# A change to a kernel

A Trainium2 kernel in raw Bass. Each change is traced through the code before it is run; then its result is given, and at the end why.

## The inputs

From the reference program:

~~~python
kernel_name = 'mk_vit_tower_cls_d1_tok_img1024_r4_9b7a0b'
~~~

The reference program's inputs, by name, type and shape:

~~~text
x: float32 [32, 3, 96, 96]
cls_tok: float32 [1, 1, 256]
L0_tok_W: float32 [768, 256]
L0_tok_b: float32 [256]
L0_tok_cls_token: float32 [1, 1, 256]
L0_tok_pos_embedding: float32 [1, 37, 256]
L0_tok_gamma: float32 [256]
L0_tok_beta: float32 [256]
L0_attn_W_in: float32 [256, 256]
L0_attn_W_k: float32 [256, 256]
L0_attn_W_v: float32 [256, 256]
L0_attn_W_q: float32 [256, 256]
L0_attn_W_beta: float32 [256, 256]
L0_attn_b_beta: float32 [8, 32]
L0_attn_W_out: float32 [256, 256]
L0_ffn_wq: float32 [256, 256]
L0_ffn_wk: float32 [256, 256]
L0_ffn_wv: float32 [256, 256]
L0_ffn_wo: float32 [256, 256]
L0_ffn_w_router: float32 [256, 8]
L0_ffn_wg: float32 [8, 256, 704]
L0_ffn_wu: float32 [8, 256, 704]
L0_ffn_wd: float32 [8, 704, 256]
L0_ffn_g1: float32 [256]
L0_ffn_g2: float32 [256]
~~~

## The kernel

This version passes the check below. Parts that the changes do not touch are left out, as marked.

~~~python
from contextlib import ExitStack
import concourse.bass as bass
from concourse import mybir
from concourse.alu_op_type import AluOpType as ALU
ACT = mybir.ActivationFunctionType
AX = mybir.AxisListType
F32 = mybir.dt.float32
BF16 = mybir.dt.bfloat16
ds = bass.ds
P = 128
IMAGES = 32
PATCHES = 36
T = PATCHES + 2
E = 256
EC = E // P
DPATCH = 768
DC = DPATCH // P
PAIRS = IMAGES // 2
SLOT = 64
TOKENS = IMAGES * T
# ... lines 21 to 23 left out
CHUNK = B8 * T
HEADS, DH = 16, 16
HG = HEADS // EC
# ... lines 27 to 31 left out
EPS_LN = 1e-5
EPS_RMS = 1e-6
class Mem:
# ... lines 35 to 42 left out
    def sb(self, name, shape, dt=F32):
        return self.stack.enter_context(self.nc.sbuf_tensor(name, shape, dt))
    def sem(self, name):
        return self.nc.alloc_semaphore(f"{self.stage}_{name}")
def pair_columns(ap, p, n=1):
    return ap[:, :, ds(p * 2 * T, 2 * T * n)].rearrange("q c (i t) -> q c i t", t=T)
def tokens_stage(nc, d, ps, h_all, zT, ident):
    GROUP = 4
    GROUPS = PAIRS // GROUP
    with Mem(nc, "tokens") as m:
# ... lines 53 to 56 left out
        add = m.sb("tok_add", [P, E])
        n1, n2 = m.sb("tok_normed", [P, GROUP, E]), m.sb("tok_scaled", [P, GROUP, E])
        stats, stats2 = m.sb("tok_stats", [P, GROUP, 6]), m.sb("tok_stats2", [P, GROUP, 6])
        mv = m.sb("tok_mv", [P, 2, GROUP, 2])
        ve, sd, rs = m.sb("tok_ve", [P, 2, GROUP]), m.sb("tok_sd", [P, 2, GROUP]), m.sb("tok_rs", [P, 2, GROUP])
        z = m.sb("tok_z", [P, GROUP, E])
        w_in, tab_in = m.sem("w_in"), m.sem("tab_in")
        x_in = [m.sem(f"x_in{s}") for s in range(GROUP)]
        add_ready, proj_done, h_ready, stats_ready, mv_ready = (m.sem(n) for n in (
            "add_ready", "proj_done", "h_ready", "stats_ready", "mv_ready"))
        ve_ready, sd_ready, rs_ready = m.sem("ve_ready"), m.sem("sd_ready"), m.sem("rs_ready")
# ... lines 68 to 85 left out
        def _(pe):
# ... lines 87 to 94 left out
            def turn(g, first):
                for s in range(GROUP):
                    pe.wait_ge(z_ready, GROUP * g + s + 1)
                    if not first:
                        pe.wait_ge(zt_out, GROUP * g + (s + 1 - GROUP))
                    for c in range(EC):
                        mm = pe.transpose(ps[:, GROUP + s, c * P:(c + 1) * P], z[:, s, c * P:(c + 1) * P], ident[:])
                    mm.then_inc(zt_done, 1)
# ... lines 103 to 112 left out
        def _(dve):
# ... lines 114 to 116 left out
            def alone(sem, value):
                dve.wait_ge(add_ready, 1)
                dve.wait_ge(sem, value)
# ... lines 120 to 158 left out
        def _(act):
# ... lines 160 to 163 left out
            def copy_out(g):
                for s in range(GROUP):
                    act.wait_ge(zt_done, GROUP * g + s + 1)
                    src = ps[:, GROUP + s, 0:E].rearrange("q (c i t) -> q c i t", c=EC, i=2)
                    for c in range(EC):
                        cp = act.activation(pair_columns(zT, GROUP * g + s)[:, c], src[:, c, :, 0:T], ACT.Copy)
# ... lines 170 to 175 left out
def projections_stage(nc, d, ps, zT, kn, qn, v_rows):
    TILES = -(-TOKENS // P)
    NV = 2 * E
    with Mem(nc, "projections") as m:
# ... lines 180 to 199 left out
        cells = [(n, c) for n in range(B4) for c in range(EC)]
        def cols(n):
# ... lines 202 to 226 left out
        def _(pe):
            pe.wait_ge(wts_in, 96)
            def product(w, src, bank, n, c):
                for k in range(EC):
                    mm = pe.matmul(ps[:, bank, 0:CHUNK], w[:, k, c * P:(c + 1) * P], src[:, k, cols(n)],
                                   start=(k == 0), stop=(k == EC - 1))
                return mm
# ... lines 234 to 298 left out
        def _(dve):
# ... lines 300 to 305 left out
            dve.wait_ge(n_ready, len(cells))
            dve.tensor_scalar(nrm[:], nrm[:], 1e-6, None, ALU.add).then_inc(e_ready, 1)
            dve.wait_ge(e_ready, 1)
            dve.reciprocal(nrm[:], nrm[:]).then_inc(r_ready, 1)
            dve.wait_ge(r_ready, 1)
            dve.wait_ge(kc_ready, len(cells))
            dve.tensor_tensor(kT[:], kT[:], nrm[:], ALU.mult).then_inc(k_ready, 1)
            for i in range(TILES):
# ... lines 314 to 318 left out
                dve.tensor_tensor(vb[0:rows, s, E:], ps[0:rows, s, E:], bb[0:rows], ALU.add).then_inc(bx_ready, 1)
                dve.tensor_copy(vb[0:rows, s, 0:E], ps[0:rows, s, 0:E]).then_inc(v_ready, 1)
                dve.wait_ge(bt_ready, i + 1)
                dve.tensor_scalar(vb[0:rows, s, E:], vb[0:rows, s, E:], 0.5, 0.5, ALU.mult, ALU.add).then_inc(b_ready, 1)
                dve.wait_ge(p0_ready, i + 1)
                dve.tensor_tensor(rest[0:rows, s], vb[0:rows, s], parts[0:rows, s, 0], ALU.subtract).then_inc(r1_ready, 1)
# ... lines 325 to 327 left out
def scan_stage(nc, d, ps, kn, qn, v_rows, o_rows):
    HALF = B8 // 2
    N = HALF * E
    LAST = T - 1
    with Mem(nc, "scan") as m:
        S = [m.sb(f"state{a}", [P, N]) for a in range(2)]
# ... lines 334 to 342 left out
        p_ready, r_done, u_ready, a_ready, s_ready, q_ready, o_done, t_ready = (
            [m.sem(f"{n}{a}") for a in range(2)] for n in (
                "p_ready", "r_done", "u_ready", "a_ready", "s_ready", "q_ready", "o_done", "t_ready"))
        beta_done, beta_ready, v1_done, o_out = (m.sem(n) for n in ("beta_done", "beta_ready", "v1_done", "o_out"))
        row_in, stored = ([m.sem(f"{n}{s}") for s in range(2)] for n in ("row_in", "stored"))
        zeroed, row_zeroed, const_in = m.sem("zeroed"), m.sem("row_zeroed"), m.sem("const_in")
# ... lines 349 to 356 left out
        def cycles(eng, cycle, first=4, last=LAST + 1):
# ... lines 358 to 365 left out
        def _(sp):
            for t, src in ((sel, "part_rows_to_block"), (neg, "minus_block_ones"), (osel, "block_sum_to_row")):
                sp.dma_start(t[:], d[src]).then_inc(const_in, 16)
            rows = v_rows.rearrange("(g b t) (a n) -> a g b t n", g=B4, t=T, a=PARTS)
            def load(t, s):
                for a in range(PARTS):
                    sp.dma_start(vrow[B4 * a:B4 * a + B4, s].rearrange("q b k m -> q b (k m)"),
                                 rows[a][:, :, ds(t, 1), :].rearrange("g b t n -> g b (t n)")).then_inc(row_in[s], 16)
# ... lines 374 to 388 left out
            for s in range(2):
                sp.wait_ge(stored[s], 16 * 4 * (T // 2))
        @block.gpsimd
        def _(pool):
            def cycle(c, s, i=None):
                for a in range(2):
                    pool.wait_ge(beta_ready, 2 * c + 1 + a)
                    if i is None and c == 0:
                        pool.wait_ge(zeroed, 2)
                    else:
                        pool.wait_ge(s_ready[a], c)
                    pool.tensor_tensor(Tb[a][:], bsb[a][:], S[a][:], ALU.mult).then_inc(t_ready[a], 1)
            cycles(pool, cycle, last=LAST)
        @block.scalar
        def _(act):
            def beta_copy(a, c, first):
# ... lines 405 to 407 left out
                act.activation(bsb[a][:], ps[:, 4:6, :].rearrange("q n x -> q (n x)"), ACT.Copy).then_inc(beta_ready, 1)
            def tanh(a, n):
                act.wait_ge(a_ready[a], n)
                act.activation(S[a][:], Tb[a][:], ACT.Tanh).then_inc(s_ready[a], 1)
# ... lines 412 to 429 left out
        def _(dve):
            for s in range(2):
                ms = dve.memset(vrow[:, s].rearrange("q b k m -> q (b k m)"), 0.0)
            ms.then_inc(row_zeroed, 1)
            for a in range(2):
                dve.memset(S[a][:], 0.0).then_inc(zeroed, 1)
            dve.wait_ge(zeroed, 2)
            def s_kn(a, c, first):
                if not first:
                    dve.wait_ge(s_ready[a], c)
                dve.tensor_tensor(st(Pb[a][:]), st(S[a][:]), vec(kn, c, a), ALU.mult).then_inc(p_ready[a], 1)
            def s_q(a, t, first):
# ... lines 442 to 444 left out
                dve.tensor_tensor(st(Qb[a][:]), st(S[a][:]), vec(qn, t, a), ALU.mult).then_inc(q_ready[a], 1)
            def update(a, t):
                dve.wait_ge(r_done[a], t + 1)
                dve.tensor_tensor(D(a), D(a), vec(kn, t, a), ALU.mult).then_inc(u_ready[a], 1)
                dve.wait_ge(u_ready[a], t + 1)
                dve.wait_ge(t_ready[a], t + 1)
                dve.tensor_tensor(Tb[a][:], ps[:, 2 * a:2 * a + 2, :].rearrange("q n x -> q (n x)"), Tb[a][:],
                                  ALU.add).then_inc(a_ready[a], 1)
            def cycle(c, s, i=None):
                front, back = i is not None or c <= LAST, i is not None or c >= 1
# ... lines 455 to 466 left out
        def _(pe):
# ... lines 468 to 484 left out
            def cycle(c, s, i=None):
                front, back = i is not None or c <= LAST, i is not None or c >= 1
# ... lines 487 to 491 left out
                if back:
                    pe.wait_ge(q_ready[0], c)
# ... lines 494 to 496 left out
                if front:
                    if back:
                        pe.wait_ge(a_ready[1], c)
                    rows(0, 1, s, 2, True).then_inc(v1_done, 1)
                if i is not None or c < LAST:
                    passes = (c + 1) // 2 if i is None else i + s
                    pe.wait_ge(row_in[1 - s], 48 * passes + 48)
                    pe.wait_ge(a_ready[0], c + 1)
# ... lines 505 to 507 left out
                if front:
                    pe.wait_ge(p_ready[1], c + 1)
                    sums(1)
                if back:
                    pe.wait_ge(q_ready[1], c)
                    outs(1, 1 - s)
            pe.wait_ge(row_in[0], 48)
            rows(1, 0, 0, 4, False).then_inc(beta_done, 1)
            rows(0, 0, 0, 0, True)
            cycles(pe, cycle)
def row(ap, p):
    return ap[:, ds(p, 1), :].rearrange("q a e -> q (a e)")
def ring(eng, step, count=PAIRS):
    for s in range(2):
        step(s, s, True)
    with eng.Fori(1, count // 2) as i:
# ... lines 524 to 563 stand in the diff
                         zero[:].rearrange("q (a e) -> q a e", a=1).broadcast_to([P, TILES, E])).then_inc(emptied, 16)
# ... lines 565 to 680 stand in the diff
        block = m.stack.enter_context(nc.Block())
        @block.sync
        def _(sp):
            for k, src in enumerate(("wq", "wk", "wq_perm", "wk_perm")):
                sp.dma_start(w[:, k], d[src]).then_inc(w_in, 16)
            sp.dma_start(cos[:], d["cos"]).then_inc(w_in, 16)
            sp.dma_start(sin[:], d["sin"]).then_inc(w_in, 16)
        @block.tensor
        def _(pe):
            pe.wait_ge(w_in, 96)
            for j, (n, c) in enumerate(cells):
                if j >= 2:
# ... lines 693 to 714 stand in the diff
            for j, (n, c) in enumerate(cells):
                for k, dst in enumerate((qr, kr)):
                    pool.wait_ge(t1_ready, 2 * j + k + 1)
                    pool.wait_ge(t2_ready, 2 * j + k + 1)
                    pool.tensor_tensor(dst[:, c, n * NW:(n + 1) * NW], t1[:, j % 2, k], t2[:, j % 2, k], ALU.add
                                       ).then_inc(r_ready, 1)
            pool.wait_ge(r_ready, 2 * len(cells))
def attention_stage(nc, d, ps, xnT, qr, kr, h_all, xh_all, ss, ident):
    W = HG * T
    with Mem(nc, "attention") as m:
        wv, wo = m.sb("wv", [P, EC, E]), m.sb("wo", [P, EC, E])
        causal = m.sb("causal", [P, T])
        hmask = m.sb("head_mask", [P, HG])
        q = m.sb("q_pair", [P, 2, EC, P])
        x = m.sb("xn_pair", [P, 2, EC, 2, 2, SLOT])
        km = m.sb("k_masked", [P, 2, EC, 2, HG, T])
        v2 = m.sb("v_blocks", [P, 2, 2, HEADS // 2, 2, DH])
        sc = m.sb("scores", [P, 2, HEADS, T])
        pr = m.sb("probs", [P, 2, HEADS, SLOT])
        pt = m.sb("probs_t", [P, 2, HEADS // 2, P])
        mx, sm, ri = m.sb("max", [P, 2, HEADS]), m.sb("sum", [P, 2, HEADS]), m.sb("inv_sum", [P, 2, HEADS])
# ... lines 736 to 741 stand in the diff
            "c_in", "zeroed", "x_ready", "q_ready", "k_ready", "v_done", "v_out", "s_done", "sc_ready", "mx_ready",
            "sub_ready", "p_ready", "sum_ready", "ri_ready", "pt_done", "pt_out", "pv_done", "at_ready", "at_done",
            "at_out", "wo_done", "hh_ready", "r_ready", "ss_ready"))
        block = m.stack.enter_context(nc.Block())
        PT, SC, VB, PV, AT, WO = 0, 2, 4, 5, 6, 7
        def cycles(eng, cycle):
            for c in range(4):
                cycle(c, c % 2, False)
            with eng.Fori(2, PAIRS // 2) as i:
                for s in range(2):
                    cycle(2 * i + s, s, True)
            cycle(PAIRS, 0, False)
            cycle(PAIRS + 1, 1, False)
        def has(c, loop, lag):
            return loop or 0 <= c - lag < PAIRS
        @block.sync
        def _(sp):
            for t, src in ((wv, "wv"), (wo, "wo"), (causal, "causal"), (hmask, "head_mask")):
# ... lines 760 to 779 stand in the diff
                mul.then_inc(k_ready, 1)
            ring(pool, prepare)
        @block.tensor
        def _(pe):
            pe.wait_ge(c_in, 64)
            def cycle(c, s, loop):
                if has(c, loop, 2):
                    pe.wait_ge(at_ready, c - 1)
                    if loop or c > 2:
                        pe.wait_ge(at_out, c - 2)
                    for e in range(EC):
                        mm = pe.transpose(ps[:, AT, e * P:(e + 1) * P], at[:, s, e * P:(e + 1) * P], ident[:])
                    mm.then_inc(at_done, 1)
# ... lines 793 to 800 left out
                if has(c, loop, 0):
# ... lines 802 to 809 left out
                    pe.wait_ge(q_ready, c + 1)
# ... lines 811 to 838 left out
        def _(act):
            def cycle(c, s, loop):
                if has(c, loop, 2):
# ... lines 842 to 844 left out
                    act.activation(atT[:, s], ps[:, AT, 0:E], ACT.Copy).then_inc(at_out, 1)
                if has(c, loop, 1):
                    act.wait_ge(pt_done, c)
                    act.activation(pt[:, 1 - s].rearrange("q h k -> q (h k)"),
                                   ps[:, PT:PT + 2, :].rearrange("q n x -> q (n x)"), ACT.Copy).then_inc(pt_out, 1)
                if has(c, loop, 0):
# ... lines 851 to 853 left out
                    else:
                        act.wait_ge(zeroed, 2)
                    for k in range(2):
                        rows = slice(SLOT * k, SLOT * k + SLOT)
                        src = ps[rows, VB, :].rearrange("q (i h a e) -> q i h a e", i=2, a=2, e=DH)
                        cp = act.activation(v2[rows, s, :, :, k, :], src[:, :, :, k, :], ACT.Copy)
                    cp.then_inc(v_out, 1)
# ... lines 861 to 864 left out
                    act.activation(pr[:, s, :, 0:T], sc[:, s], ACT.Exp, scale=float(DH) ** -0.5).then_inc(p_ready, 1)
                if has(c, loop, 2):
                    act.wait_ge(hh_ready, c - 1)
                    if loop or c > 2:
                        act.wait_ge(ss_ready, c - 2)
                    act.activation(junk[:], row(xh_all, c - 2), ACT.Square, accum_out=ss[:, ds(c - 2, 1)]
                                   ).then_inc(ss_ready, 1)
            cycles(act, cycle)
            act.wait_ge(ss_ready, PAIRS)
        @block.vector
        def _(dve):
            dve.memset(v2[:].rearrange("q s i h a e -> q (s i h a e)"), 0.0).then_inc(zeroed, 1)
            dve.memset(pr[:].rearrange("q s h k -> q (s h k)"), 0.0).then_inc(zeroed, 1)
# ... lines 878 to 880 left out
            def cycle(c, s, loop):
                if has(c, loop, 1):
# ... lines 883 to 885 left out
                    dve.tensor_reduce(sm[:, 1 - s], pr[:, 1 - s, :, 0:T], AX.X, ALU.add).then_inc(sum_ready, 1)
                    dve.wait_ge(sum_ready, c)
                    dve.reciprocal(ri[:, 1 - s], sm[:, 1 - s]).then_inc(ri_ready, 1)
                if has(c, loop, 0):
# ... lines 890 to 893 left out
                    for e in range(EC):
                        add = dve.tensor_tensor(sc[:, s, HG * e:HG * e + HG],
                                                ps[:, SC + e, 0:W].rearrange("q (h t) -> q h t", t=T), mask, ALU.add)
                    add.then_inc(sc_ready, 1)
# ... lines 898 to 900 left out
                    dve.tensor_tensor(sc[:, s], sc[:, s], per_head(mx, s, T), ALU.subtract).then_inc(sub_ready, 1)
                if has(c, loop, 1):
# ... lines 903 to 906 left out
                    dve.tensor_tensor(at[:, 1 - s].rearrange("q (h e) -> q h e", e=DH),
                                      ps[:, PV, 0:E].rearrange("q (h e) -> q h e", e=DH),
                                      per_head(ri, 1 - s, DH), ALU.mult).then_inc(at_ready, 1)
                if has(c, loop, 2):
                    p = c - 2
                    dve.wait_ge(wo_done, c - 1)
                    dve.tensor_tensor(row(xh_all, p), ps[:, WO, 0:E], row(xh_all, p), ALU.add).then_inc(hh_ready, 1)
                    dve.wait_ge(hh_ready, c - 1)
                    dve.tensor_tensor(row(h_all, p), row(xh_all, p), row(h_all, p), ALU.add).then_inc(r_ready, 1)
            cycles(dve, cycle)
            dve.wait_ge(r_ready, PAIRS)
def router_stage(nc, d, ps, h_all, xh_all, ss, wg, wu, w_in, slot_hi, slot_lo, w_hi, w_lo, tile_expert, x_slots, ident):
    with Mem(nc, "router") as m:
        wr = m.sb("w_router", [P, EC, EXPERTS])
        g2 = m.sb("g2_rows", [P, E])
        ms, rm, rr = (m.sb(n, [P, PAIRS]) for n in ("hh_ms", "hh_rms", "hh_rrms"))
# ... lines 923 to 930 left out
        before, allones = m.sb("rows_before", [P, P]), m.sb("all_ones", [P, P])
        valid, off = m.sb("valid_rows", [P, 1]), m.sb("off_slots", [P, 1])
        starts, index = m.sb("tile_starts", [P, TOKENS // P + 1]), m.sb("tile_index", [P, TILES])
        cnt, end, first = (m.sb(n, [P, EXPERTS]) for n in ("tiles_of", "tile_end", "first_slot"))
# ... lines 935 to 938 left out
        (c_in, ms_ready, rm_ready, rr_ready, xs_ready, xf_ready, xt_done, xt_out, l_done, l_ready, chain, e_ready,
         top_ready, left_ready, chosen_ready, rank_done, slots_ready, scattered) = (m.sem(n) for n in (
# ... lines 941 to 945 left out
        def _(sp):
            for t, src in ((wr, "w_router"), (g2, "g2_rows"), (before, "rows_before"), (allones, "all_ones"),
                           (valid, "valid_rows"), (off, "off_slots"), (starts, "tile_starts"), (index, "tile_index")):
                sp.dma_start(t[:], d[src]).then_inc(c_in, 16)
            for e in range(EXPERTS):
                for t, src in ((wg, "wg"), (wu, "wu")):
                    sp.dma_start(t[:, e], d[src][e]).then_inc(w_in, 16)
# ... lines 953 to 962 left out
        def _(pe):
            pe.wait_ge(c_in, 128)
            def turn(p, s, first):
                pe.wait_ge(xf_ready, p + 1)
                if not first:
                    pe.wait_ge(xt_out, p - 1)
                for c in range(EC):
                    mm = pe.transpose(ps[:, s, c * P:(c + 1) * P], xf[:, s, c * P:(c + 1) * P], ident[:])
                mm.then_inc(xt_done, 1)
                pe.wait_ge(xt_out, p + 1)
                if not first:
                    pe.wait_ge(l_ready, p - 1)
                for c in range(EC):
                    mm = pe.matmul(ps[:, 2 + s, 0:EXPERTS], xp[:, s, c, :], wr[:, c, :], start=(c == 0), stop=(c == EC - 1))
                mm.then_inc(l_done, 1)
# ... lines 978 to 983 left out
        def _(act):
            act.wait_ge(ms_ready, 1)
            act.activation(rm[:], ms[:], ACT.Sqrt).then_inc(rm_ready, 1)
            def out(p, s, first):
                act.wait_ge(xt_done, p + 1)
                if not first:
                    act.wait_ge(l_done, p - 1)
                act.activation(xp[:, s].rearrange("q c n -> q (c n)"), ps[:, s, 0:E], ACT.Copy).then_inc(xt_out, 1)
# ... lines 992 to 995 left out
        def _(dve):
# ... lines 997 to 1007 left out
            def scaled(p, s, first):
                if not first:
                    dve.wait_ge(xt_done, p - 1)
                dve.scalar_tensor_tensor(out=xf[:, s], in0=row(xh_all, p), scalar=rr[:, ds(p, 1)], in1=g2[:],
                                         op0=ALU.mult, op1=ALU.mult).then_inc(xf_ready, 1)
# ... lines 1013 to 1093 left out
def experts_stage(nc, d, ps, wg, wu, wd, w_in, tile_expert, x_slots, y_slots, ident):
# ... lines 1095 to 1097 left out
    G, U, HT, XT, Y = 0, 2, 4, 6, 7
    with Mem(nc, "experts") as m:
        x = m.sb("x_tile", [P, 2, E])
        xT = m.sb("xT_tile", [P, 2, E])
        g, h = m.sb("gate", [P, 2, HID]), m.sb("hidden", [P, 2, HID])
        hT = m.sb("hiddenT", [P, 2, FULL + 1, P])
        y = m.sb("y_tile", [P, 2, E])
        (xt_done, xt_out, gu_done, g_ready, h_ready, ht_done, ht_out, y_done, y_ready) = (m.sem(n) for n in (
            "xt_done", "xt_out", "gu_done", "g_ready", "h_ready", "ht_done", "ht_out", "y_done", "y_ready"))
        x_in, y_out = ([m.sem(f"{n}{s}") for s in range(2)] for n in ("x_in", "y_out"))
# ... lines 1108 to 1119 left out
        def _(sp):
            for s in range(2):
                sp.dma_start(x[:, s], tile(x_slots, s)).then_inc(x_in[s], 16)
            def cycle(c, s, loop):
                if loop or c + 2 < TILES:
                    sp.wait_ge(xt_done, c + 1)
# ... lines 1126 to 1133 left out
        def _(pe):
            def turn_x(t, s, n):
# ... lines 1136 to 1138 left out
                mm.then_inc(xt_done, 1)
            def expert(t):
                return pe.value_load(tile_expert[0:1, ds(t, 1)], min_val=0, max_val=EXPERTS - 1)
            def cycle(c, s, loop):
                if loop or 1 <= c:
                    pe.wait_ge(h_ready, 2 * c)
# ... lines 1145 to 1151 left out
                if loop or c < TILES:
                    e = expert(c)
                    pe.wait_ge(xt_out, c + 1)
# ... lines 1155 to 1163 left out
                if loop or 1 <= c:
# ... lines 1165 to 1173 left out
                    mm.then_inc(y_done, 1)
            pe.wait_ge(w_in, 16 * (2 * EXPERTS + 1))
# ... lines 1176 to 1186 left out
        def _(act):
            def x_copy(t, s, first):
                act.wait_ge(xt_done, t + 1)
                if not first:
                    act.wait_ge(gu_done, 2 * t - 2)
                act.activation(xT[:, s], ps[:, XT, 0:E], ACT.Copy).then_inc(xt_out, 1)
            def cycle(c, s, loop):
                if loop or 1 <= c:
                    act.wait_ge(ht_done, c)
                    if loop or c >= 3:
                        act.wait_ge(y_done, c - 2)
                    act.activation(hT[:, 1 - s, 0:FULL].rearrange("q j n -> q (j n)"),
                                   ps[:, HT:HT + 2, :].rearrange("q n x -> q (n x)")[:, 0:FULL * P], ACT.Copy)
                    act.activation(hT[0:TAIL, 1 - s, FULL], ps[0:TAIL, HT + FULL // 4, (FULL % 4) * P:(FULL % 4 + 1) * P],
                                   ACT.Copy).then_inc(ht_out, 1)
                if loop or c < TILES:
                    for k in range(2):
                        act.wait_ge(gu_done, 2 * c + k + 1)
                        if loop or c >= 2:
                            act.wait_ge(h_ready, 2 * c + k - 3)
# ... lines 1207 to 1213 left out
        def _(dve):
            def cycle(c, s, loop):
                if loop or c < TILES:
                    for k in range(2):
# ... lines 1218 to 1220 left out
                        dve.tensor_tensor(h[:, s, k * HALF:(k + 1) * HALF], ps[:, U + k, 0:HALF],
                                          g[:, s, k * HALF:(k + 1) * HALF], ALU.mult).then_inc(h_ready, 1)
                if loop or 1 <= c:
                    dve.wait_ge(y_done, c)
                    if loop or c >= 3:
                        y_stored(c, s, loop)
                    dve.tensor_copy(y[:, 1 - s], ps[:, Y, 0:E]).then_inc(y_ready, 1)
# ... lines 1228 to 1244 left out
def combine_stage(nc, h_all, slot_hi, slot_lo, w_hi, w_lo, y_slots, out):
    RING = 4
    GROUP = 4
    with Mem(nc, "combine") as m:
        y = m.sb("y_rows", [P, 2, RING, E])
        zeroed, added = m.sem("zeroed"), [m.sem("added_hi"), m.sem("added_lo")]
        y_in = [m.sem(f"y_in{s}") for s in range(RING)]
        stored = m.sem("out_stored")
        block = m.stack.enter_context(nc.Block())
        @block.gpsimd
        def _(pool):
            pool.wait_ge(zeroed, 1)
# ... lines 1257 to 1264 left out
        def _(dve):
            dve.memset(y[:].rearrange("q k s e -> q (k s e)"), 0.0).then_inc(zeroed, 1)
            for p in range(PAIRS):
                dve.wait_ge(y_in[p % RING], 32 * (p // RING) + 32)
                for k, w in enumerate((w_hi, w_lo)):
                    if k:
                        dve.wait_ge(added[0], p + 1)
                    dve.scalar_tensor_tensor(out=h_all[:, p], in0=y[:, k, p % RING], scalar=w[:, p:p + 1],
                                             in1=h_all[:, p], op0=ALU.mult, op1=ALU.add).then_inc(added[k], 1)
# ... lines 1274 to 1282 left out
def build(nc, d, out):
    v_rows = nc.dram_tensor("v_rows", (TOKENS, PARTS * 2 * E), BF16).ap()
    o_rows = nc.dram_tensor("o_rows", (IMAGES, T, E), F32).ap()
    x_slots = nc.dram_tensor("x_slots", (TILES * P, E), F32).ap()
    y_slots = nc.dram_tensor("y_slots", (TILES * P, E), F32).ap()
    with nc.psum_tensor("ps", [P, 8, 512], F32) as ps, Mem(nc) as m:
        ident = m.sb("ident", [P, P])
        h_all = m.sb("h_all", [P, PAIRS, E])
        w_in = m.sem("expert_w_in")
        with nc.cleanup_on_exit(), Mem(nc) as cell:
            kn = cell.sb("kn", [P, NH_CELL, CHUNK])
            qn = cell.sb("qn", [P, NH_CELL, CHUNK])
            with Mem(nc) as early:
                zT = early.sb("zT", [P, EC, TOKENS])
                tokens_stage(nc, d, ps, h_all, zT, ident)
                projections_stage(nc, d, ps, zT, kn, qn, v_rows)
            scan_stage(nc, d, ps, kn, qn, v_rows, o_rows)
        xh_all = m.sb("xh_all", [P, PAIRS, E])
# ... lines 1301 to 1307 stand in the diff
        wg, wu = (m.sb(n, [P, EXPERTS, EC, HID]) for n in ("expert_wg", "expert_wu"))
        slot_hi, slot_lo = (m.sb(n, [P, PAIRS], mybir.dt.int32) for n in ("slot_hi", "slot_lo"))
        w_hi, w_lo = m.sb("w_hi", [P, PAIRS]), m.sb("w_lo", [P, PAIRS])
        tile_expert = m.sb("tile_expert", [P, TILES], mybir.dt.int32)
        router_stage(nc, d, ps, h_all, xh_all, ss, wg, wu, w_in, slot_hi, slot_lo, w_hi, w_lo, tile_expert, x_slots,
                     ident)
        experts_stage(nc, d, ps, wg, wu, wd, w_in, tile_expert, x_slots, y_slots, ident)
        combine_stage(nc, h_all, slot_hi, slot_lo, w_hi, w_lo, y_slots, out)
def host_layout(np, bf16, inp):
    f = {k: np.ascontiguousarray(v) for k, v in inp.items()}
    a = {}
    def chunked(w):
        k = w.shape[0] // P
        return np.ascontiguousarray(w.reshape(k, P, w.shape[1]).transpose(1, 0, 2))
    x = f["x"].reshape(IMAGES, 3, 6, 16, 6, 16).transpose(0, 1, 3, 5, 2, 4).reshape(IMAGES, DC, P, PATCHES)
    xT = np.zeros((PAIRS, P, DC, 2, SLOT), np.float32)
    xT[..., 2:T] = x.reshape(PAIRS, 2, DC, P, PATCHES).transpose(0, 3, 2, 1, 4)
# ... lines 1325 to 1345 left out
    a["g1"] = np.ascontiguousarray(f["L0_ffn_g1"].reshape(EC, P).T)
    a["w_router"] = chunked(f["L0_ffn_w_router"])
    a["g2_rows"] = np.ascontiguousarray(np.broadcast_to(f["L0_ffn_g2"].reshape(1, E), (P, E)))
    a["wg"], a["wu"] = (np.stack([chunked(w) for w in f[f"L0_ffn_{n}"]]) for n in ("wg", "wu"))
    wd = np.zeros((EXPERTS, -(-HID // P) * P, E), np.float32)
    wd[:, :HID] = f["L0_ffn_wd"]
    a["wd"] = np.ascontiguousarray(np.stack([chunked(w) for w in wd]).transpose(1, 0, 2, 3))
    p = np.arange(P)
    a["ident"] = np.eye(P, dtype=np.float32)
    block = p // NCELL
    a["block_ones"] = (block[:, None] == block[None]).astype(np.float32)
    a["minus_block_ones"] = -a["block_ones"]
    osel = np.zeros((P, 4, P), np.float32)
    for k in range(4):
        osel[p, k, B4 * k + block] = 1.0
    a["block_sum_to_row"] = osel
    rows = (p[:, None] < PARTS * B4) & (p[:, None] % B4 == block[None])
    a["part_rows_to_block"] = rows.astype(bf16)
# ... lines 1364 to 1373 stand in the diff
    a["valid_rows"] = valid.astype(np.float32)[:, None]
    a["off_slots"] = np.where(valid, 0.0, TILES * P + 1.0 + p).astype(np.float32)[:, None]
    a["rows_before"] = (p[:, None] < p[None]).astype(np.float32)
    a["all_ones"] = np.ones((P, P), np.float32)
    a["tile_starts"] = np.ascontiguousarray(np.broadcast_to(P * np.arange(TOKENS // P + 1, dtype=np.float32),
                                                            (P, TOKENS // P + 1)))
    a["tile_index"] = np.ascontiguousarray(np.broadcast_to(np.arange(TILES, dtype=np.float32), (P, TILES)))
    a["head_mask"] = (p[:, None] // DH == np.arange(HG)[None]).astype(np.float32)
    return a
def kernel(**inputs):
    import ml_dtypes
    import numpy as np
    import concourse.bacc as bacc
    from concourse.bass_utils import run_bass_kernel_spmd
    nc = bacc.Bacc("TRN2", target_bir_lowering=False, num_devices=1)
    arrays = host_layout(np, ml_dtypes.bfloat16, inputs)
# ... lines 1390 to 1395 left out
~~~

## The check

Each version is built for the chip and then run in the instruction-level simulator with its race detector on. The run must end, and the outputs must be finite and agree with the reference within bounds. A version can fail by a data race, a semaphore race, a deadlock, NaN or inf, wrong values, a read of memory that it has not written, or a refusal by the build. The simulator fills memory that was never written with NaN and refuses most reads of bytes that still belong to an earlier tile.

## Change 1, to the kernel above

~~~diff
--- before.py
+++ after.py
@@ -524,40 +524,48 @@
         for s in range(2):
             step(2 * i + s, s, False)
 def cell_output_stage(nc, d, ps, o_pad, h_all, xh_all, xnT, ident, wd, w_late, x_slots):
+    GROUP = 4
+    GROUPS = PAIRS // GROUP
+    CT, Y, XT = 0, 2, 6
     with Mem(nc, "cell_output") as m:
         wo = m.sb("w_out_t", [P, EC, E])
         g1 = m.sb("g1_cols", [P, EC])
-        o = m.sb("o_tile", [P, 2, E])
-        th, a = m.sb("o_tanh", [P, 2, E]), m.sb("o_gate", [P, 2, E])
-        cell = m.sb("cell", [P, 2, E])
-        cellT = m.sb("cellT", [P, 2, E])
-        stats = m.sb("h1_stats", [P, PAIRS, 6])
-        mv = m.sb("h1_mv", [P, PAIRS, 2])
-        ve, sd, rs = m.sb("h1_ve", [P, PAIRS]), m.sb("h1_sd", [P, PAIRS]), m.sb("h1_rs", [P, PAIRS])
-        ss, ms, rm, rr = (m.sb(n, [P, PAIRS]) for n in ("xh_ss", "xh_ms", "xh_rms", "xh_rrms"))
-        junk = m.sb("xh_squares", [P, E])
+        o = m.sb("o_tile", [P, GROUP, E])
+        th, a = m.sb("o_tanh", [P, GROUP, E]), m.sb("o_gate", [P, GROUP, E])
+        cell = m.sb("cell", [P, GROUP, E])
+        cellT = m.sb("cellT", [P, GROUP, E])
+        stats, mv = m.sb("h1_stats", [P, GROUP, 6]), m.sb("h1_mv", [P, GROUP, 2])
+        ve, sd, rs, vr, ms, rm, rr = (m.sb(n, [P, GROUP]) for n in (
+            "h1_ve", "h1_sd", "h1_rs", "h1_vr", "xh_ms", "xh_rms", "xh_rrms"))
+        xn = m.sb("xn", [P, GROUP, E])
         zero = m.sb("empty_slot", [P, E])
-        zero_ready, emptied = m.sem("zero_ready"), m.sem("emptied")
-        xn = m.sb("xn", [P, 2, E])
-        (w_in, zeroed, th_ready, a_ready, c_ready, ct_done, ct_out, y_done, h_ready, st_ready, mv_ready, ve_ready,
-         sd_ready, rs_ready, xh_ready, ss_ready, ms_ready, rm_ready, rr_ready, xn_ready, xt_done, xt_out) = (
-            m.sem(n) for n in ("w_in", "zeroed", "th_ready", "a_ready", "c_ready", "ct_done", "ct_out", "y_done",
-                               "h_ready", "st_ready", "mv_ready", "ve_ready", "sd_ready", "rs_ready", "xh_ready",
-                               "ss_ready", "ms_ready", "rm_ready", "rr_ready", "xn_ready", "xt_done", "xt_out"))
-        o_in = [m.sem("o_in0"), m.sem("o_in1")]
+        (w_in, zeroed, zero_ready, emptied, th_ready, a_ready, c_ready, ct_done, ct_out, y_done, h_ready, st_ready,
+         mv_ready, ve_ready, sd_ready, rs_ready, xh_ready, vr_ready, ms_ready, rm_ready, rr_ready, xn_ready, xt_done,
+         xt_out) = (
+            m.sem(n) for n in (
+                "w_in", "zeroed", "zero_ready", "emptied", "th_ready", "a_ready", "c_ready", "ct_done", "ct_out",
+                "y_done", "h_ready", "st_ready", "mv_ready", "ve_ready", "sd_ready", "rs_ready", "xh_ready",
+                "vr_ready", "ms_ready", "rm_ready", "rr_ready", "xn_ready", "xt_done", "xt_out"))
+        o_in = [m.sem(f"o_in{s}") for s in range(GROUP)]
         block = m.stack.enter_context(nc.Block())
+        def bank(first_bank, s):
+            return ps[:, first_bank + s % 2, 0:E]
         @block.sync
         def _(sp):
+            sp.wait_ge(zeroed, 1)
+            def load(g, first):
+                for s in range(GROUP):
+                    if not first:
+                        sp.wait_ge(c_ready, GROUP * g + (s + 1 - GROUP))
+                    for k in range(2):
+                        sp.dma_start(o[SLOT * k:SLOT * k + T, s],
+                                     o_pad[ds(2 * GROUP * g + 2 * s + k, 1)].rearrange("a t m -> (a t) m")
+                                     ).then_inc(o_in[s], 16)
+            load(0, True)
             sp.dma_start(wo[:], d["W_out"]).then_inc(w_in, 16)
             sp.dma_start(g1[:], d["g1"]).then_inc(w_in, 16)
-            sp.wait_ge(zeroed, 1)
-            def load(p, s, first):
-                if not first:
-                    sp.wait_ge(c_ready, p - 1)
-                for k in range(2):
-                    sp.dma_start(o[SLOT * k:SLOT * k + T, s], o_pad[ds(2 * p + k, 1)].rearrange("a t m -> (a t) m")
-                                 ).then_inc(o_in[s], 16)
-            ring(sp, load)
+            with sp.Fori(1, GROUPS) as g:
+                load(g, False)
             sp.dma_start(wd[:], d["wd"]).then_inc(w_late, 16)
             sp.wait_ge(zero_ready, 1)
             sp.dma_start(x_slots.rearrange("(n q) e -> q n e", q=P),
@@ -565,116 +573,147 @@
             sp.wait_ge(emptied, 16)
         @block.scalar
         def _(act):
-            def gate(p, s, first):
-                act.wait_ge(o_in[s], 32 * (p // 2) + 32 if first else 16 * (p - s) + 32)
-                if not first:
-                    act.wait_ge(a_ready, p - 1)
-                act.activation(th[:, s], o[:, s], ACT.Tanh, scale=0.5).then_inc(th_ready, 1)
-                act.wait_ge(ct_done, p + 1)
-                if not first:
-                    act.wait_ge(y_done, p - 1)
-                act.activation(cellT[:, s], ps[:, s, 0:E], ACT.Copy).then_inc(ct_out, 1)
-            ring(act, gate)
-            act.wait_ge(ve_ready, 1)
-            act.activation(sd[:], ve[:], ACT.Sqrt).then_inc(sd_ready, 1)
-            def squares(p):
-                act.wait_ge(xh_ready, p + 1)
-                act.activation(junk[:], row(xh_all, p), ACT.Square, accum_out=ss[:, ds(p, 1)]).then_inc(ss_ready, 1)
-            squares(0)
-            with act.Fori(1, PAIRS) as p:
-                act.wait_ge(ss_ready, p)
-                squares(p)
-            act.wait_ge(ms_ready, 1)
-            act.activation(rm[:], ms[:], ACT.Sqrt).then_inc(rm_ready, 1)
-            with act.Fori(0, PAIRS // 2) as i:
-                for s in range(2):
-                    act.wait_ge(xt_done, 2 * i + s + 1)
+            def tanh(g, first):
+                for s in range(GROUP):
+                    act.wait_ge(o_in[s], 32 * g + 32)
+                    if not first:
+                        act.wait_ge(a_ready, GROUP * g + (s + 1 - GROUP))
+                    act.activation(th[:, s], o[:, s], ACT.Tanh, scale=0.5).then_inc(th_ready, 1)
+            def copy_cell(g, first):
+                for s in range(GROUP):
+                    act.wait_ge(ct_done, GROUP * g + s + 1)
+                    if not first:
+                        act.wait_ge(y_done, GROUP * g + (s + 1 - GROUP))
+                    act.activation(cellT[:, s], bank(CT, s), ACT.Copy).then_inc(ct_out, 1)
+            def copy_xn(g):
+                for s in range(GROUP):
+                    act.wait_ge(xt_done, GROUP * g + s + 1)
+                    src = bank(XT, s).rearrange("q (c i t) -> q c i t", c=EC, i=2)
                     for c in range(EC):
-                        cp = act.activation(xnT[:, c, ds((2 * i + s) * P, P)], ps[:, 4 + s, c * P:(c + 1) * P],
-                                            ACT.Copy, scale=g1[:, c:c + 1])
+                        cp = act.activation(pair_columns(xnT, GROUP * g + s)[:, c], src[:, c, :, 0:T], ACT.Copy,
+                                            scale=g1[:, c:c + 1])
                     cp.then_inc(xt_out, 1)
+            def roots(g):
+                act.wait_ge(ve_ready, g + 1)
+                act.activation(sd[:], ve[:], ACT.Sqrt).then_inc(sd_ready, 1)
+                act.wait_ge(ms_ready, g + 1)
+                act.activation(rm[:], ms[:], ACT.Sqrt).then_inc(rm_ready, 1)
+            act.wait_ge(w_in, 32)
+            tanh(0, True)
+            tanh(1, False)
+            copy_cell(0, True)
+            roots(0)
+            with act.Fori(1, GROUPS - 1) as g:
+                tanh(g + 1, False)
+                copy_cell(g, False)
+                copy_xn(g - 1)
+                roots(g)
+            copy_cell(GROUPS - 1, False)
+            copy_xn(GROUPS - 2)
+            roots(GROUPS - 1)
+            copy_xn(GROUPS - 1)
         @block.tensor
         def _(pe):
+            def turn(g, first):
+                for s in range(GROUP):
+                    pe.wait_ge(c_ready, GROUP * g + s + 1)
+                    if not first or s >= 2:
+                        pe.wait_ge(ct_out, GROUP * g + s - 1)
+                    for c in range(EC):
+                        mm = pe.transpose(bank(CT, s)[:, c * P:(c + 1) * P], cell[:, s, c * P:(c + 1) * P], ident[:])
+                    mm.then_inc(ct_done, 1)
+            def product(g, first):
+                for s in range(GROUP):
+                    pe.wait_ge(ct_out, GROUP * g + s + 1)
+                    if not first:
+                        pe.wait_ge(h_ready, GROUP * g + (s + 1 - GROUP))
+                    for c in range(EC):
+                        mm = pe.matmul(ps[:, Y + s, 0:E], cellT[:, s, c * P:(c + 1) * P], wo[:, c, :],
+                                       start=(c == 0), stop=(c == EC - 1))
+                    mm.then_inc(y_done, 1)
+            def turn_xn(g, first):
+                for s in range(GROUP):
+                    pe.wait_ge(xn_ready, GROUP * g + s + 1)
+                    if not first or s >= 2:
+                        pe.wait_ge(xt_out, GROUP * g + s - 1)
+                    for c in range(EC):
+                        mm = pe.transpose(bank(XT, s)[:, c * P:(c + 1) * P], xn[:, s, c * P:(c + 1) * P], ident[:])
+                    mm.then_inc(xt_done, 1)
             pe.wait_ge(w_in, 32)
-            def turn(p, s, first):
-                pe.wait_ge(c_ready, p + 1)
-                if not first:
-                    pe.wait_ge(ct_out, p - 1)
-                for c in range(EC):
-                    mm = pe.transpose(ps[:, s, c * P:(c + 1) * P], cell[:, s, c * P:(c + 1) * P], ident[:])
-                mm.then_inc(ct_done, 1)
-                pe.wait_ge(ct_out, p + 1)
-                if not first:
-                    pe.wait_ge(h_ready, p - 1)
-                for c in range(EC):
-                    mm = pe.matmul(ps[:, 2 + s, 0:E], cellT[:, s, c * P:(c + 1) * P], wo[:, c, :],
-                                   start=(c == 0), stop=(c == EC - 1))
-                mm.then_inc(y_done, 1)
-            ring(pe, turn)
-            def turn_xn(p, s, first):
-                pe.wait_ge(xn_ready, p + 1)
-                if not first:
-                    pe.wait_ge(xt_out, p - 1)
-                for c in range(EC):
-                    mm = pe.transpose(ps[:, 4 + s, c * P:(c + 1) * P], xn[:, s, c * P:(c + 1) * P], ident[:])
-                mm.then_inc(xt_done, 1)
-            ring(pe, turn_xn)
+            turn(0, True)
+            product(0, True)
+            turn(1, False)
+            product(1, False)
+            turn_xn(0, True)
+            with pe.Fori(2, GROUPS) as g:
+                turn(g, False)
+                product(g, False)
+                turn_xn(g - 1, False)
+            turn_xn(GROUPS - 1, False)
         @block.vector
         def _(dve):
             dve.memset(o[:].rearrange("q a e -> q (a e)"), 0.0).then_inc(zeroed, 1)
             dve.memset(zero[:], 0.0).then_inc(zero_ready, 1)
-            def front(p, s, first):
-                dve.wait_ge(th_ready, p + 1)
-                dve.scalar_tensor_tensor(out=a[:, s], in0=th[:, s], scalar=1.0, in1=o[:, s], op0=ALU.add, op1=ALU.mult
-                                         ).then_inc(a_ready, 1)
-                dve.wait_ge(a_ready, p + 1)
-                if not first:
-                    dve.wait_ge(ct_done, p - 1)
-                dve.scalar_tensor_tensor(out=cell[:, s], in0=a[:, s], scalar=0.5, in1=o[:, s], op0=ALU.mult,
-                                         op1=ALU.mult).then_inc(c_ready, 1)
-            def back(p, s):
-                dve.wait_ge(y_done, p + 1)
-                dve.tensor_tensor(row(h_all, p), ps[:, 2 + s, 0:E], row(h_all, p), ALU.add).then_inc(h_ready, 1)
-                dve.wait_ge(h_ready, p + 1)
-                dve.bn_stats(row(stats, p), row(h_all, p)).then_inc(st_ready, 1)
-            front(0, 0, True)
-            front(1, 1, True)
-            back(0, 0)
-            with dve.Fori(1, PAIRS // 2) as i:
-                front(2 * i, 0, False)
-                back(2 * i - 1, 1)
-                front(2 * i + 1, 1, False)
-                back(2 * i, 0)
-            back(PAIRS - 1, 1)
-            dve.wait_ge(st_ready, PAIRS)
-            for p in range(PAIRS):
-                dve.bn_aggr(mv[:, p], stats[:, p]).then_inc(mv_ready, 1)
-            dve.wait_ge(mv_ready, PAIRS)
-            dve.tensor_scalar(ve[:], mv[:, :, 1], EPS_LN, None, ALU.add).then_inc(ve_ready, 1)
-            dve.wait_ge(sd_ready, 1)
-            dve.reciprocal(rs[:], sd[:]).then_inc(rs_ready, 1)
-            dve.wait_ge(rs_ready, 1)
-            with dve.Fori(0, PAIRS) as p:
-                dve.tensor_scalar(row(xh_all, p), row(h_all, p), mv[:, ds(p, 1), 0], rs[:, ds(p, 1)],
-                                  ALU.subtract, ALU.mult).then_inc(xh_ready, 1)
-            dve.wait_ge(ss_ready, PAIRS)
-            dve.tensor_scalar(ms[:], ss[:], 1.0 / E, EPS_RMS, ALU.mult, ALU.add).then_inc(ms_ready, 1)
-            dve.wait_ge(rm_ready, 1)
-            dve.reciprocal(rr[:], rm[:]).then_inc(rr_ready, 1)
-            dve.wait_ge(rr_ready, 1)
-            dve.wait_ge(xh_ready, PAIRS)
-            def scaled(p, s, first):
-                if not first:
-                    dve.wait_ge(xt_done, p - 1)
-                dve.tensor_scalar(xn[:, s], row(xh_all, p), rr[:, ds(p, 1)], None, ALU.mult).then_inc(xn_ready, 1)
-            ring(dve, scaled)
+            def alone(sem, value):
+                dve.wait_ge(zero_ready, 1)
+                dve.wait_ge(sem, value)
+            def front(g, first):
+                for s in range(GROUP):
+                    dve.wait_ge(th_ready, GROUP * g + s + 1)
+                    dve.scalar_tensor_tensor(out=a[:, s], in0=th[:, s], scalar=1.0, in1=o[:, s], op0=ALU.add,
+                                             op1=ALU.mult).then_inc(a_ready, 1)
+                for s in range(GROUP):
+                    dve.wait_ge(a_ready, GROUP * g + s + 1)
+                    if not first:
+                        dve.wait_ge(ct_done, GROUP * g + (s + 1 - GROUP))
+                    dve.scalar_tensor_tensor(out=cell[:, s], in0=a[:, s], scalar=0.5, in1=o[:, s], op0=ALU.mult,
+                                             op1=ALU.mult).then_inc(c_ready, 1)
+            def back(g, first):
+                for s in range(GROUP):
+                    dve.wait_ge(y_done, GROUP * g + s + 1)
+                    dve.tensor_tensor(row(h_all, GROUP * g + s), ps[:, Y + s, 0:E], row(h_all, GROUP * g + s), ALU.add
+                                      ).then_inc(h_ready, 1)
+                alone(h_ready, GROUP * g + GROUP)
+                for s in range(GROUP):
+                    dve.bn_stats(stats[:, s], row(h_all, GROUP * g + s)).then_inc(st_ready, 1)
+                alone(st_ready, GROUP * g + GROUP)
+                for s in range(GROUP):
+                    dve.bn_aggr(mv[:, s], stats[:, s]).then_inc(mv_ready, 1)
+                dve.wait_ge(mv_ready, GROUP * g + GROUP)
+                dve.tensor_scalar(ve[:], mv[:, :, 1], EPS_LN, None, ALU.add).then_inc(ve_ready, 1)
+                dve.wait_ge(sd_ready, g + 1)
+                dve.reciprocal(rs[:], sd[:]).then_inc(rs_ready, 1)
+                dve.wait_ge(rs_ready, g + 1)
+                dve.tensor_tensor(vr[:], mv[:, :, 1], rs[:], ALU.mult).then_inc(vr_ready, 1)
+                dve.wait_ge(vr_ready, 2 * g + 1)
+                dve.tensor_tensor(vr[:], vr[:], rs[:], ALU.mult).then_inc(vr_ready, 1)
+                dve.wait_ge(vr_ready, 2 * g + 2)
+                dve.tensor_scalar(ms[:], vr[:], EPS_RMS, None, ALU.add).then_inc(ms_ready, 1)
+                for s in range(GROUP):
+                    dve.tensor_scalar(row(xh_all, GROUP * g + s), row(h_all, GROUP * g + s), mv[:, s, 0:1],
+                                      rs[:, s:s + 1], ALU.subtract, ALU.mult).then_inc(xh_ready, 1)
+                dve.wait_ge(rm_ready, g + 1)
+                dve.reciprocal(rr[:], rm[:]).then_inc(rr_ready, 1)
+                dve.wait_ge(rr_ready, g + 1)
+                for s in range(GROUP):
+                    dve.wait_ge(xh_ready, GROUP * g + s + 1)
+                    if not first:
+                        dve.wait_ge(xt_done, GROUP * g + (s + 1 - GROUP))
+                    dve.tensor_scalar(xn[:, s], row(xh_all, GROUP * g + s), rr[:, s:s + 1], None, ALU.mult
+                                      ).then_inc(xn_ready, 1)
+            front(0, True)
+            front(1, False)
+            back(0, True)
+            with dve.Fori(1, GROUPS - 1) as g:
+                front(g + 1, False)
+                back(g, False)
+            back(GROUPS - 1, False)
 def rotary_stage(nc, d, ps, xnT, qr, kr):
-    NW = 512
-    SLOTS = PAIRS * P // NW
-    cells = [(n, c) for n in range(SLOTS) for c in range(EC)]
+    NW = CHUNK
+    cells = [(n, c) for n in range(TOKENS // NW) for c in range(EC)]
     with Mem(nc, "rotary") as m:
         w = m.sb("w_rope", [P, 4, EC, E])
-        cos, sin = m.sb("cos", [P, SLOT]), m.sb("sin", [P, SLOT])
+        cos, sin = m.sb("cos", [P, T]), m.sb("sin", [P, T])
         t1, t2 = m.sb("rope_cos", [P, 2, 2, NW]), m.sb("rope_sin", [P, 2, 2, NW])
         w_in, mm_done, t1_ready, t2_ready, r_ready = (m.sem(n) for n in (
             "w_in", "mm_done", "t1_ready", "t2_ready", "r_ready"))
@@ -693,22 +732,22 @@
                     pe.wait_ge(t2_ready, 2 * j - 2)
                 for k in range(4):
                     for e in range(EC):
-                        mm = pe.matmul(ps[:, 4 * (j % 2) + k, :], w[:, k, e, c * P:(c + 1) * P],
+                        mm = pe.matmul(ps[:, 4 * (j % 2) + k, 0:NW], w[:, k, e, c * P:(c + 1) * P],
                                        xnT[:, e, n * NW:(n + 1) * NW], start=(e == 0), stop=(e == EC - 1))
                 mm.then_inc(mm_done, 1)
         @block.vector
         def _(dve):
             dve.wait_ge(w_in, 96)
             def tab(t):
-                return t[:].rearrange("q (a t) -> q a t", a=1).broadcast_to([P, NW // SLOT, SLOT])
+                return t[:].rearrange("q (a t) -> q a t", a=1).broadcast_to([P, NW // T, T])
             for j, (n, c) in enumerate(cells):
                 dve.wait_ge(mm_done, j + 1)
                 if j >= 2:
                     dve.wait_ge(r_ready, 2 * j - 2)
                 for k in range(2):
                     for t, table, bank, ready in ((t1, cos, k, t1_ready), (t2, sin, 2 + k, t2_ready)):
-                        dve.tensor_tensor(t[:, j % 2, k].rearrange("q (a t) -> q a t", t=SLOT),
-                                          ps[:, 4 * (j % 2) + bank, :].rearrange("q (a t) -> q a t", t=SLOT),
+                        dve.tensor_tensor(t[:, j % 2, k].rearrange("q (a t) -> q a t", t=T),
+                                          ps[:, 4 * (j % 2) + bank, 0:NW].rearrange("q (a t) -> q a t", t=T),
                                           tab(table), ALU.mult).then_inc(ready, 1)
         @block.gpsimd
         def _(pool):
@@ -736,6 +775,7 @@
         at = m.sb("attn", [P, 2, E])
         atT = m.sb("attnT", [P, 2, E])
         junk = m.sb("hh_squares", [P, E])
+        emptied = m.sem("emptied")
         (c_in, zeroed, x_ready, q_ready, k_ready, v_done, v_out, s_done, sc_ready, mx_ready, sub_ready, p_ready,
          sum_ready, ri_ready, pt_done, pt_out, pv_done, at_ready, at_done, at_out, wo_done, hh_ready, r_ready,
          ss_ready) = (m.sem(n) for n in (
@@ -760,20 +800,22 @@
                 sp.dma_start(t[:], d[src]).then_inc(c_in, 16)
         @block.gpsimd
         def _(pool):
+            pool.memset(x[:].rearrange("q s c i k t -> q (s c i k t)"), 0.0).then_inc(emptied, 1)
+            pool.memset(q[:].rearrange("q s c n -> q (s c n)"), 0.0).then_inc(emptied, 1)
             pool.wait_ge(c_in, 64)
+            pool.wait_ge(emptied, 2)
             def prepare(p, s, first):
-                cols = ds(p * P, P)
                 if not first:
                     pool.wait_ge(v_done, p - 1)
                 for k in range(2):
-                    cp = pool.tensor_copy(x[:, s, :, :, k, :], xnT[:, :, cols].rearrange("q c (i t) -> q c i t", i=2))
+                    cp = pool.tensor_copy(x[:, s, :, :, k, 0:T], pair_columns(xnT, p))
                 cp.then_inc(x_ready, 1)
                 if not first:
                     pool.wait_ge(s_done, p - 1)
-                pool.tensor_copy(q[:, s], qr[:, :, cols]).then_inc(q_ready, 1)
+                pool.tensor_copy(q[:, s].rearrange("q c (i t) -> q c i t", i=2)[:, :, :, 0:T], pair_columns(qr, p)).then_inc(q_ready, 1)
                 for c in range(EC):
                     for k in range(2):
-                        keys = kr[:, c, ds(p * P + SLOT * k, T)].rearrange("q (a t) -> q a t", a=1)
+                        keys = kr[:, c, ds(2 * T * p + T * k, T)].rearrange("q (a t) -> q a t", a=1)
                         mask = hmask[:].rearrange("q (h a) -> q h a", a=1)
                         mul = pool.tensor_tensor(km[:, s, c, k], keys.broadcast_to([P, HG, T]),
                                                  mask.broadcast_to([P, HG, T]), ALU.mult)
@@ -1301,7 +1343,7 @@
         ss = m.sb("hh_ss", [P, PAIRS])
         wd = m.sb("expert_wd", [P, EXPERTS, HID // P + 1, E])
         with Mem(nc) as att:
-            xnT, qr, kr = (att.sb(n, [P, EC, PAIRS * P]) for n in ("xnT", "q_rot", "k_rot"))
+            xnT, qr, kr = (att.sb(n, [P, EC, TOKENS]) for n in ("xnT", "q_rot", "k_rot"))
             cell_output_stage(nc, d, ps, o_rows, h_all, xh_all, xnT, ident, wd, w_in, x_slots)
             rotary_stage(nc, d, ps, xnT, qr, kr)
             attention_stage(nc, d, ps, xnT, qr, kr, h_all, xh_all, ss, ident)
@@ -1364,10 +1406,8 @@
     freq = 1.0 / 10000.0 ** (np.arange(0, DH, 2, dtype=np.float32) / DH)
     ang = np.einsum("i,j->ij", np.arange(T, dtype=np.float32), freq)
     ang = np.concatenate([ang, ang], -1)[:, p % DH].T
-    cos, sin = np.zeros((P, SLOT), np.float32), np.zeros((P, SLOT), np.float32)
-    cos[:, :T] = np.cos(ang)
-    sin[:, :T] = np.sin(ang) * np.where(p % DH < DH // 2, -1.0, 1.0)[:, None]
-    a["cos"], a["sin"] = cos.astype(np.float32), sin.astype(np.float32)
+    sign = np.where(p % DH < DH // 2, -1.0, 1.0)[:, None]
+    a["cos"], a["sin"] = np.cos(ang).astype(np.float32), (np.sin(ang) * sign).astype(np.float32)
     t = p % SLOT
     a["causal"] = np.where(np.arange(T)[None] > t[:, None], -1e30, 0.0).astype(np.float32)
     valid = p % SLOT < T
~~~

### Trace

1. Hunks in order.
 - `cell_output_stage` buffers: rings of 2 become rings of `GROUP` = 4 (`o`, `th`, `a`, `cell`, `cellT`, `xn`). The statistics become per group; `junk` and `ss` go and `vr` comes. Banks: `CT` 0-1, `Y` 2-5, `XT` 6-7.
 - Sync, scalar, tensor and vector bodies are software-pipelined over 4 groups. The RMS term comes from the variance.
 - `rotary_stage`: `NW = CHUNK`, tables [P, T], PSUM slices `0:NW`.
 - `attention_stage`: semaphore `emptied`, Pool memsets of `x` and `q`, copies of `T` columns, keys at `2*T*p + T*k`.
 - `build`: `xnT`, `qr`, `kr` become [P, EC, TOKENS].
 - `host_layout`: unpadded `cos` and `sin`.

2. Loads. `sp.wait_ge(zeroed, 1)` precedes every load, so the memset of `o` cannot erase a row. The image index is 8g+2s+k = 2p+k with p = 4g+s; the last is 24+6+1 = 31. Reloading slot s waits `c_ready` 4g+s-3: g=1, s=0 gives 1, and g=3, s=3 gives 12. That `cell` op is the last reader of `o`, and it follows `a_ready` and `th_ready`. Could next-group bytes satisfy `o_in[s]` >= 32g+32 early? They are issued only after `c_ready`, which follows the tanh that passed the previous wait. Each wait therefore sees full multiples from its own two DMAs, as the Trainium skill's DMA page requires.

3. `th` and `a`. Tanh of group g waits `a_ready` 4g+s-3, the previous reader of `th[:, s]`. `a[:, s]` is rewritten after `th_ready` 4g+s+1, which follows `o_in`, which follows `c_ready` of the former reader. `cell[:, s]` is rewritten after `ct_done` 4g+s-3. These are closed by semaphores, not by queue order.

4. Banks 0-1. Transpose number n = 4g+s uses bank s%2 and waits `ct_out` n-1, exactly the copy-out of transpose n-2. In group 0, s=2 waits 1 and s=3 waits 2; in group 1, s=0 waits 3. `cellT[:, s]` waits `y_done` 4g+s-3, the matmul that last read it. Product bank 2+s waits `h_ready` 4g+s-3, the last DVE read. Banks 6-7 follow the same n-1 rule through `xt_out`. Are two engines ever on one bank? Each reuse waits for the reader, and different s at distance one are different banks, so the collision rule of the PSUM page is kept.

5. Deadlock over the first trips. ACT: tanh(0), tanh(1), copy_cell(0), roots(0).
 - tanh(1) needs `o_in` 64, from loads gated by `c_ready` 1..4, which front(0) gives after tanh(0) without any `ct_done` wait.
 - DVE front(1) then waits `ct_done` 1..4. PE turn(0) at s=2 needs `ct_out` 1 from copy_cell(0), which follows only tanh(1). tanh(1) needs nothing of front(1), so nothing cycles.
 - back(0) needs `y_done` 1..4 from product(0), which precedes turn(1). roots(0) needs `ve_ready` 1 and `ms_ready` 1, both given before the `rm_ready` 1 wait.
 - PE turn(1), s=2, waits `ct_out` 5, from copy_cell(1) in ACT trip 1 after tanh(2). tanh(2) needs `c_ready` 5..8 and `a_ready` 5..8, done in front(1).

6. Middle and last trips. ACT trip g=2: tanh(3), copy_cell(2), copy_xn(1), roots(2). PE trip 2: turn(2), product(2), turn_xn(1). DVE trip 2: front(3), back(2). copy_xn(1) needs turn_xn(1), which needs `xn_ready` 5..8 from back(1), already served by roots(1) of ACT trip 1. front(3) needs `ct_done` 9..12, served by copy_cell(2). Tail: copy_cell(3), copy_xn(2), roots(3), copy_xn(3) against PE turn(3), product(3), turn_xn(2), turn_xn(3). turn_xn(3), s=2, waits `xt_out` 13, the first of copy_xn(3), so it advances. Counts end at 16 for each per-pair semaphore.

7. Single-buffered statistics. `ve` is rewritten after the previous `sd_ready`; `ms` after the previous `rm_ready`. `sd` and `rm` are rewritten by ACT only after `ve_ready` or `ms_ready` of the new group, and DVE had waited for `rs_ready` and `rr_ready` of the old one. `mv` and `rs` have readers in the `xh` ops, all waited by `xh_ready`. Is `rr` overwritten under the old `xn` ops? `rm_ready` g+1 comes from roots(g), which ACT runs after copy_xn(g-1), hence after `xt_done` and `xn_ready` 4g. That closes it. `vr_ready` steps 2g+1 and 2g+2 order both multiplies.

8. Arithmetic. The mean square of `xh` is var/(var+eps) = var·rs², which is what `vr` holds, plus `EPS_RMS`. Pad rows have var 0 or an unchanged finite value. With zero variance `ms` = 1e-6 and `rr` is about 1000 on zero `xh`, so no infinity. Pad rows of `o` are zero, from the memset. How pad rows of `h_all` were filled lies in left-out lines that the change does not touch.

9. Layout of `xnT`. `bank(XT, s)` splits 256 into 2×2×64; `src[:, c, :, 0:T]` is [128, 2, 38], matching `pair_columns(xnT, p)[:, c]`. The last pair writes columns 1140..1215 of 1216. The `g1` scale is covered by `act.wait_ge(w_in, 32)`.

10. Rotary. `scan_stage` views banks `2a:2a+2` (1024 columns) as `N = HALF*E`, so HALF = 4 and B8 = 8; CHUNK = 304. 1216/304 = 4, and each chunk is 8 whole images, so `tab` repeats [8, 38] aligned. 304 columns fit a bank. Pool reads `t1` whole, now 304 wide, into `n * NW` columns, so every column of `qr` and `kr` is written. Host tables are (P, T) with the same sign. Layout of the arrays: `[:, p % DH]` followed by `.T` gives row-major values in numpy, and the elementwise product keeps that.

11. Attention. `x` and `q` pads were formerly copied from padded data; now the Pool memsets write them, and `pool.wait_ge(emptied, 2)` orders Pool after Pool. Copies write only `0:T`, so the pads stay zero through both slots. Image k's keys start at 76p+38k; the last ends at 1216. Shapes are [128, 2, 2, 38] on both sides. Printed readers of `xnT`, `qr` and `kr` are only these copies. Zero pad queries give finite scores, and pad values of `x` give zero `v`.

12. Space. Six rings grow by 2 KiB each, while `xnT`, `qr` and `kr` shrink by 6.5 KiB each, a net fall. Semaphores grow by three. The new vector operands have at most one PSUM tensor input.

13. Forecast. The riskiest new accesses are the single-buffered `rr` and the two-bank `CT` ring; `roots(g)` after `copy_xn(g - 1)` and `pe.wait_ge(ct_out, GROUP * g + s - 1)` close them. No cycle, uninitialised pad or wrong index was found, so the version should pass.

Verdict before the run: it passes the check (chance of passing: 88 in 100).

### Result

The version passed the check.

## Why change 1 passed

A near version failed with a data race:

~~~text
PsumBankConflict: PSUM bank conflict (core 0): Activation READ(ps) and the earlier PE WRITE(ps) both use PSUM bank 0, partitions 0-31, and nothing orders them: the earlier instruction is PE instruction #816 and engine Activation is only synchronized with PE instructions through #814.
Prior Instruction I-2286 :  PE Matmult out=[dt.float32@ps_set+384:[[4096, 128], [1, 128]]] in=[dt.float32@ident_set:[[128, 128], [1, 128]], dt.float32@cell_set+384:[[1024, 128], [1, 128]]] start_tensor_calc=True stop_tensor_calc=True is_transpose=True tile_size=(128, 128) tile_position=(0, 0)  update:S[cell_output_ct_done]++1
[cut]
~~~

From that version to this one:

~~~diff
--- before.py
+++ after.py
@@ -549,6 +549,6 @@
         o_in = [m.sem(f"o_in{s}") for s in range(GROUP)]
         block = m.stack.enter_context(nc.Block())
-        def half_bank(bank, s):
-            return ps[:, bank + s // 2, (s % 2) * E:(s % 2 + 1) * E]
+        def bank(first_bank, s):
+            return ps[:, first_bank + s % 2, 0:E]
         @block.sync
         def _(sp):
@@ -585,9 +585,9 @@
                     if not first:
                         act.wait_ge(y_done, GROUP * g + (s + 1 - GROUP))
-                    act.activation(cellT[:, s], half_bank(CT, s), ACT.Copy).then_inc(ct_out, 1)
+                    act.activation(cellT[:, s], bank(CT, s), ACT.Copy).then_inc(ct_out, 1)
             def copy_xn(g):
                 for s in range(GROUP):
                     act.wait_ge(xt_done, GROUP * g + s + 1)
-                    src = half_bank(XT, s).rearrange("q (c i t) -> q c i t", c=EC, i=2)
+                    src = bank(XT, s).rearrange("q (c i t) -> q c i t", c=EC, i=2)
                     for c in range(EC):
                         cp = act.activation(pair_columns(xnT, GROUP * g + s)[:, c], src[:, c, :, 0:T], ACT.Copy,
@@ -618,8 +618,8 @@
                 for s in range(GROUP):
                     pe.wait_ge(c_ready, GROUP * g + s + 1)
-                    if not first:
-                        pe.wait_ge(ct_out, GROUP * g + (s + 1 - GROUP))
+                    if not first or s >= 2:
+                        pe.wait_ge(ct_out, GROUP * g + s - 1)
                     for c in range(EC):
-                        mm = pe.transpose(half_bank(CT, s)[:, c * P:(c + 1) * P], cell[:, s, c * P:(c + 1) * P], ident[:])
+                        mm = pe.transpose(bank(CT, s)[:, c * P:(c + 1) * P], cell[:, s, c * P:(c + 1) * P], ident[:])
                     mm.then_inc(ct_done, 1)
             def product(g, first):
@@ -635,8 +635,8 @@
                 for s in range(GROUP):
                     pe.wait_ge(xn_ready, GROUP * g + s + 1)
-                    if not first:
-                        pe.wait_ge(xt_out, GROUP * g + (s + 1 - GROUP))
+                    if not first or s >= 2:
+                        pe.wait_ge(xt_out, GROUP * g + s - 1)
                     for c in range(EC):
-                        mm = pe.transpose(half_bank(XT, s)[:, c * P:(c + 1) * P], xn[:, s, c * P:(c + 1) * P], ident[:])
+                        mm = pe.transpose(bank(XT, s)[:, c * P:(c + 1) * P], xn[:, s, c * P:(c + 1) * P], ident[:])
                     mm.then_inc(xt_done, 1)
             pe.wait_ge(w_in, 32)
~~~

The riskiest place is the pair of two-bank transpose rings, `CT` (banks 0-1) and `XT` (banks 6-7), each carrying four tiles per group. `bank(first_bank, s)` places tile s in `first_bank + s % 2`, so consecutive transposes use different banks. A bank returns two transposes later, and `if not first or s >= 2: pe.wait_ge(ct_out, GROUP * g + s - 1)` holds PE until ScalarE has copied the bank's previous tile out. `xt_out` does the same for `XT`.

The near version put tiles s = 0, 1 in one bank by column halves and made PE wait only for the tile four earlier. ScalarE, released by `ct_done` for s = 0, could read bank 0 while PE wrote s = 1 into its other half. The message names that: a transpose of `cell_set+384` to `ps_set+384` (the second half's second chunk), with ScalarE synchronized only through PE #814, not #816. Disjoint columns do not help: the PSUM page says two engines must not be in the same bank and 32-partition quadrant at once, whatever the addresses.

On a chip. No chip run of this version is shown, and a pass in the simulator leaves that open.

The trace in hindsight. The forecast was right. Step 4 decided it: it checked the n-1 wait against the bank's previous copy-out and noted that neighbouring s use different banks. Step 12's numbers hold: the six rings `o`, `th`, `a`, `cell`, `cellT`, `xn` grow by 2 x 256 x 4 = 2048 bytes each, and each of `xnT`, `qr`, `kr` falls by 2 x (2048 - 1216) x 4 = 6656 bytes, which is 6.5 KiB. Its "Semaphores grow by three" holds too: `o_in` adds two, `vr_ready` replaces `ss_ready`, and attention's `emptied` adds one. Step 11 is false in "Printed readers of `xnT`, `qr` and `kr` are only these copies": the rotary matmul also reads `xnT[:, e, n * NW:(n + 1) * NW]`, and `kr` is read by the Pool multiply that fills `km`. Both follow the new layout, so the verdict is not affected. Step 8 left the pad rows of `h_all` to unprinted lines; the passing run settles that doubt in the simulator.

To carry over. When a PSUM ring is re-cut, check for each write that the other engine has finished with that whole bank, not just with those columns, and that the wait's count matches the reuse distance.
